# Transformer decoder layer with linear self-attention, cross-attention and an MLP

A Trainium2 kernel in raw Bass, and a series of changes to it. Each change is traced through the code, then its result is given.

The kernel runs sixteen groups `s`, each covering eight batches of 64 tokens, through linear self-attention, cross-attention, an MLP and layer norms. `act_program`, `dve_program` and `pool_program` walk the same `PLAN`, while PE issues the matmuls and SP issues DMAs. Each matmul result is given one of eight PSUM banks and a use number `n` by `uses`; the producer raises `full[b]`, the last reader raises `empty[b]`, and `start` waits for the n − 1 earlier releases. For the self-attention, PE's `broadcast` spreads the reciprocal denominators of batch pair `t` into bank `uses["bc", s, t]`, one 128-column block per head group `g_`. DVE multiplies `qT` by these blocks in place, and PE's `outp` then contracts `qT` with `Cb` on top of a matmul of `Dblk` and `nbeta`.

## The inputs

The reference program's inputs, by name, type and shape:

~~~text
x: float32 [128, 64, 128]
ctx_1024: float32 [128, 64, 128]
L0_attn_Wq: float32 [128, 1024]
L0_attn_bq: float32 [1024]
L0_attn_Wk: float32 [128, 1024]
L0_attn_bk: float32 [1024]
L0_attn_Wv: float32 [128, 1024]
L0_attn_bv: float32 [1024]
L0_attn_Wproj: float32 [1024, 128]
L0_attn_bproj: float32 [128]
L0_attn_wq_feat: float32 [64, 32]
L0_attn_wk_feat: float32 [64, 32]
L0_xattn_Wq: float32 [128, 128]
L0_xattn_bq: float32 [128]
L0_xattn_Wk: float32 [128, 128]
L0_xattn_bk: float32 [128]
L0_xattn_Wv: float32 [128, 128]
L0_xattn_bv: float32 [128]
L0_xattn_Wo: float32 [128, 128]
L0_xattn_bo: float32 [128]
L0_ffn_W_fc: float32 [512, 128]
L0_ffn_ln_w: float32 [512]
L0_ffn_ln_b: float32 [512]
L0_ffn_W_proj: float32 [128, 512]
~~~

## The kernel

This version passes the check below. Parts that the changes do not touch are left out, as marked.

~~~python
import numpy as np
import concourse.bass as bass
from concourse import mybir
from contextlib import ExitStack
NB = 128
T = 64
D = 128
NG = 16
H = 16
SMALL1 = (0, 64, 128, 136, 144, 176)
SMALL2 = (0, 128, 132, 260, 388, 516, 644, 772, 773, 774, 778, 781, 1293)
class Passed:
    def __init__(self, e):
        self.e, self.value = e, {}
    def wait_ge(self, sem, value):
        if self.value.get(sem.name, 0) < value:
            self.e.wait_ge(sem, value)
            self.value[sem.name] = value
WIDE = {"score": 4, "prob": 4, "bc": 4, "o": 4, "flip3": 2, "mh": 2}
BANKED = "k q ks dT bc g c o flip kproj vproj qproj score rows prob pv proj flip3 up turn down wq wk wb mh biasA bias2 nbeta gam bias3 sbar".split()
FILL = {("wk", 0, 0): 25, ("rows", 15, 0): 2}
WHOLE = "small1 small2 x1s flip3 ab1 ab2 st1 st2 st3 ap1 ap2 ap3 bias2 bias3".split()
HEAD = """
# ... lines 24 to 26 left out
PERIOD = """
# ... lines 28 to 31 left out
TAIL = """
# ... lines 33 to 42 left out
def step(word):
    word, _, lag = word.partition("@")
    on_act, word = word.endswith("+"), word.rstrip("+")
    name = word if word in WHOLE else word.rstrip("0123456789")
    return name, int(word[len(name):] or 0), int(lag or 0), on_act
# ... lines 48 to 58 left out
def decoder_kernel(nc, a, out):
    F32, F16, BF = mybir.dt.float32, mybir.dt.float16, mybir.dt.bfloat16
    ALU, ACT, AX = mybir.AluOpType, mybir.ActivationFunctionType, mybir.AxisListType
    SM = 8.0 ** -0.5
    GS = 2.0 ** -4
    two = range(2)
    with ExitStack() as ctx:
        def sb(name, cols, dt=F32, parts=128):
            return ctx.enter_context(nc.sbuf_tensor(name, [parts, cols], dt))
        def sem(name):
            return ctx.enter_context(nc.semaphore("s_" + name))
        PLAN = plan()
# ... lines 71 to 73 left out
        bank = [ctx.enter_context(nc.psum_tensor(f"bank{i}", [128, 512], F32)) for i in range(8)]
# ... lines 75 to 80 left out
        def filled(name, s, t=0):
            b, n = uses[name, s, t]
            return full[b], n
        def emptied(name, s, t=0):
            b, n = uses[name, s, t]
            return empty[b], n
# ... lines 87 to 140 left out
        s_xh, s_xl = sem("xh"), sem("xl")
        s_kown, s_Dv, s_Dblk, s_xb = sem("K_sums_placed"), sem("Dv"), sem("Dblk"), sem("xb")
        s_x1b, s_x2b = sem("x1_biased"), sem("x2_biased")
        s_qh, s_kh, s_rs = sem("Q_hi"), sem("K_hi"), sem("rs")
# ... lines 145 to 153 left out
        s_gs, s_gh, s_gl, s_gT = sem("g_scaled"), sem("g_hi"), sem("g_lo"), [sem(f"g{t}_transposed") for t in range(4)]
        by_head = "p (g n) -> p g n"
        s_st, s_mv, s_ve, s_rstd, s_ln = [{k: sem(f"ln{k}_{n}") for k in "1234"} for n in ("stats", "mean", "var_eps", "rstd", "done")]
        ZEROS = 6
        Kown = KSz[:, :].rearrange("p (u r) -> p u r", u=8)[:, :, 0:128].rearrange("p u (t c) -> p u t c", t=4)[:, :, :, 0:4]
        def tile(t, w=128):
            return slice(t * w, t * w + w)
        def pe_program(e):
            w = Passed(e)
            fills = dict(FILL)
            def start(name, s, t=0):
                b, n = uses[name, s, t]
                if n > 1:
                    w.wait_ge(empty[b], n - 1)
                for _ in range(fills.pop((name, s, t), 0)):
                    if s == 0:
                        w.wait_ge(s_const, 1)
                        e.matmul(bank[b][:, 0:256], ones16[:, 0:128], ones16, start=True, stop=True)
                    else:
                        e.matmul(bank[b][:, :], tpj[:, 0:128], tfc[:, :], start=True, stop=True)
                return bank[b], full[b]
# ... lines 175 to 200 left out
            def acc(name, lhs, rhs, row, n):
# ... lines 202 to 214 left out
                for c in range(n):
                    m = e.matmul(bk[:, 0:128], lhs[:, tile(c)], rhs[:, tile(c)], start=(c == 0), stop=(c == n - 1 and row is None))
                if row is not None:
                    m = e.matmul(bk[:, 0:128], ones[0:1, 0:128], row[0:1, :], start=False, stop=True)
                m.then_inc(done, 1)
            def gam():
                bk, done = start("gam", 0)
                w.wait_ge(s_rows, 4)
                e.matmul(bk[:, 0:2], ones[:, :], colsum[:, :], start=True, stop=True).then_inc(done, 1)
            def sbar():
                bk, done = start("sbar", 0)
                w.wait_ge(s_const, 4)
                for c in range(4):
                    m = e.matmul(bk[:, 0:128], ones[:, :], tmp[:, tile(c)], start=(c == 0), stop=(c == 3))
                m.then_inc(done, 1)
# ... lines 230 to 237 left out
                bk, done = start("q", s, g_)
                w.wait_ge(s_xl, s + 1)
                w.wait_ge(*emptied("wq", 0))
                e.matmul(bk[:, :], Wqf[0][:, tile(g_)], xh[s % 2][:, :], start=True, stop=False)
                e.matmul(bk[:, :], Wqf[0][:, tile(g_)], xl[s % 2][:, :], start=False, stop=False)
                e.matmul(bk[:, :], Wqf[1][:, tile(g_)], xh[s % 2][:, :], start=False, stop=True).then_inc(done, 1)
            def ksum(s):
                bk, done = start("ks", s)
                for t in range(4):
                    w.wait_ge(*emptied("k", s, t))
                for t in range(4):
                    by_col = kp[:, tile(t, 512)].rearrange("p (g j f) -> p g j f", g=4, j=4)
                    for j in range(4):
                        m = e.matmul(bk[32 * j:32 * j + 32, tile(t)], ind[:, :], by_col[:, :, j, :], start=True, stop=True)
                m.then_inc(done, 1)
            def denom(s):
                bk, done = start("dT", s)
                w.wait_ge(s_kown, s + 1)
                for g_ in range(4):
                    w.wait_ge(*emptied("q", s, g_))
                for u in range(8):
                    c, g_ = u // 4, u % 4
                    for t in range(4):
                        m = e.matmul(bk[32 * t:32 * t + 32, 0:64], KSz[:, tile(4 * u + t, 32)], qT[:, tile(8 * g_ + 2 * t + c, 64)],
                                     start=(u == 0), stop=(u == 7))
                m.then_inc(done, 1)
            def broadcast(s):
                for t in range(4):
                    start("bc", s, t)
                w.wait_ge(s_small2, 16)
                w.wait_ge(s_Dblk, s + 1)
                for g_ in range(4):
                    for t in range(4):
                        rows = slice(32 * t, 32 * t + 32)
                        m = e.matmul(bank[uses["bc", s, t][0]][:, tile(g_)], spr[rows, tile(g_)], Dblk[rows, :], start=True, stop=True)
                        if g_ == 3:
                            m.then_inc(filled("bc", s, t)[0], 1)
            def gmat(s, b):
                t, r0 = b // 2, 64 * (b % 2)
                bk, done = start("g", s, b)
                w.wait_ge(s_xs[s % 2], 16 * (s // 2 + 1))
                w.wait_ge(*emptied("k", s, t))
                e.matmul(bk[:, :], xs[s % 2][r0:r0 + 64, tile(t)], kp[r0:r0 + 64, tile(t, 512)], start=True, stop=True).then_inc(done, 1)
            def cmat(s, b):
                bk, done = start("c", s, b)
                if s == 0 and b == 0:
                    for i in range(4):
                        w.wait_ge(*emptied("mh", 0, i))
                w.wait_ge(*emptied("g", s, b))
                for g_ in range(4):
                    for G, M in ((Gh, Mh), (Gl, Mh), (Gh, Ml)):
                        for j in range(4):
                            hh = 4 * g_ + j
                            m = e.matmul(bk[32 * j:32 * j + 32, tile(g_)], G[b % 4][:, tile(hh, 32)], M[:, tile(hh)], start=(G is Gh and M is Mh), stop=(M is Ml))
                m.then_inc(done, 1)
            def outp(s):
                for t in range(4):
                    start("o", s, t)
                w.wait_ge(s_Dblk, s + 1)
                if s == 0:
                    w.wait_ge(*emptied("nbeta", 0))
                for t in range(4):
                    rows = slice(32 * t, 32 * t + 32)
                    e.matmul(bank[uses["o", s, t][0]][:, 0:128], Dblk[rows, :], nbeta[rows, :], start=True, stop=False)
                for t in range(4):
                    bk, done = bank[uses["o", s, t][0]], filled("o", s, t)[0]
                    w.wait_ge(*emptied("bc", s, t))
                    w.wait_ge(*emptied("c", s, 2 * t))
                    w.wait_ge(*emptied("c", s, 2 * t + 1))
                    for g_ in range(4):
                        for bb in two:
                            b = 2 * t + bb
                            m = e.matmul(bk[64 * bb:64 * bb + 64, 0:128], qT[:, tile(8 * g_ + b, 64)], Cb[b][:, tile(g_)], start=False, stop=(g_ == 3))
                    m.then_inc(done, 1)
            def flip(s):
                bk, done = start("flip", s)
                for t in range(4):
                    w.wait_ge(s_ln["1"], 4 * s + t + 1)
                    m = e.transpose(bk[:, tile(t)], x1[s % 2][:, tile(t)], ident[:, :])
                m.then_inc(done, 1)
            def kproj(s):
                bk, done = start("kproj", s)
                w.wait_ge(s_xwl, 1)
                w.wait_ge(s_cxl, s + 1)
                e.matmul(bk[:, :], xWkh[:, :], cxs[:, 0:512], start=True, stop=False)
                e.matmul(bk[:, :], xWkh[:, :], cxs[:, 512:1024], start=False, stop=False)
                e.matmul(bk[:, :], xWkl[:, :], cxs[:, 0:512], start=False, stop=True).then_inc(done, 1)
            def qproj(s):
                bk, done = start("qproj", s)
                if s in flipped:
                    w.wait_ge(*emptied("flip", s))
                    e.matmul(bk[:, :], xWq[:, :], x1T[:, :], start=True, stop=True).then_inc(done, 1)
                else:
                    w.wait_ge(s_xwl, 1)
# ... lines 332 to 344 left out
            def score(s, tp):
# ... lines 346 to 351 left out
                for t2 in two:
                    for g_ in range(4):
                        for j in range(4):
                            bk, done = start("score", s, 4 * tp + j)
                            rows = slice(32 * j, 32 * j + 31)
                            for bb in two:
                                b, k = 4 * tp + 2 * bb + t2, 4 * tp + 2 * t2 + bb
                                m = e.matmul(bk[64 * bb:64 * bb + 64, tile(4 * t2 + g_, 64)], Qp[p][rows, tile(8 * g_ + b, 64)],
                                             Kp[p][rows, tile(8 * g_ + k, 64)], start=True, stop=True)
                            if t2 == 1 and g_ == 3:
                                m.then_inc(done, 1)
            def rows(s):
                bk, done = start("rows", s)
                for i in range(8):
                    w.wait_ge(*emptied("score", s, i))
                e.transpose(bk[0:64, 0:128], mx[s % 2][:, :], ident[:, :]).then_inc(done, 1)
            def prob(s, tp):
# ... lines 369 to 372 left out
                for t2 in two:
                    for g_ in range(4):
                        for j in range(4):
                            bk, done = start("prob", s, 4 * tp + j)
                            rows = slice(32 * j, 32 * j + 32)
                            for bb in two:
                                b, k = 4 * tp + 2 * bb + t2, 4 * tp + 2 * t2 + bb
                                m = e.matmul(bk[64 * bb:64 * bb + 64, tile(4 * t2 + g_, 64)], Kp[p][rows, tile(8 * g_ + k, 64)],
                                             Qp[p][rows, tile(8 * g_ + b, 64)], start=True, stop=True)
                            if t2 == 1 and g_ == 3:
                                m.then_inc(done, 1)
            def pv(s, tp):
# ... lines 385 to 396 left out
            def proj(s, tp):
                bk, done = start("proj", s, tp)
                if s not in split:
                    w.wait_ge(s_cT, 2 * s + tp + 1)
                    for bb in two:
# ... lines 402 to 410 left out
            def flip3(s):
                for h in two:
                    bk, done = start("flip3", s, h)
                    for t in (2 * h, 2 * h + 1):
                        w.wait_ge(s_ln["2"], 4 * s + t + 1)
                        m = e.transpose(bk[:, tile(t % 2)], x2[s % 2][:, tile(t)], ident[:, :])
                    m.then_inc(done, 1)
            def up(s, t):
# ... lines 419 to 426 left out
            def turn(s, t):
                bk, done = start("turn", s, t)
                w.wait_ge(*emptied("up", s, t))
                for c in range(4):
                    m = e.transpose(bk[:, tile(c)], g[t][:, tile(c)], ident[:, :])
                m.then_inc(done, 1)
# ... lines 433 to 471 left out
        def act_program(e):
            w = Passed(e)
            def copy(name, s, t, dst, parts=128, cols=512, scale=1.0, shape=None):
                bk = bank[uses[name, s, t][0]][0:parts, 0:cols]
                w.wait_ge(*filled(name, s, t))
                src = bk if shape is None else bk.rearrange(shape, k=4)
                e.activation(dst, src, ACT.Copy, scale=scale).then_inc(emptied(name, s, t)[0], 1)
            def hi(name, dst):
                w.wait_ge(*filled(name, 0))
                e.activation(dst[:, :], bank[uses[name, 0, 0][0]][:, :], ACT.Copy).then_inc(s_hi[name], 1)
            def mh(c2):
                for c in range(2 * c2, 2 * c2 + 2):
                    o = Mh[:, :].rearrange("p (c k a n) -> p c k a n", c=2, k=4, a=2)[:, c // 2, :, c % 2, :]
                    w.wait_ge(*filled("mh", 0, c))
                    e.activation(o, bank[uses["mh", 0, c][0]][:, :].rearrange("p (k n) -> p k n", k=4), ACT.Copy, scale=1 / GS).then_inc(s_mhh, 1)
            def nbeta_():
                w.wait_ge(*filled("nbeta", 0))
                e.activation(nb, bank[uses["nbeta", 0, 0][0]][:, 0:128], ACT.Copy)
                copy("nbeta", 0, 0, nbeta[:, :], cols=128, scale=-1e-6)
            def kexp(s, t):
                w.wait_ge(*filled("k", s, t))
                if s > 0:
                    w.wait_ge(*filled("g", s - 1, 7))
                e.activation(kp[:, tile(t, 512)], bank[uses["k", s, t][0]][:, :], ACT.Exp).then_inc(emptied("k", s, t)[0], 1)
            def qexp(s, g_):
                w.wait_ge(*filled("q", s, g_))
                w.wait_ge(*emptied("wb", 0))
                if s > 0:
                    w.wait_ge(*filled("o", s - 1, 3))
                e.activation(qT[:, tile(g_, 512)], bank[uses["q", s, g_][0]][:, :], ACT.Exp, bias=qb[:, g_:g_ + 1]).then_inc(emptied("q", s, g_)[0], 1)
            def gmat(s, b):
                if b >= 4:
                    w.wait_ge(*filled("c", s, b - 4))
                elif s > 0:
                    w.wait_ge(*filled("c", s - 1, b + 4))
                w.wait_ge(*filled("g", s, b))
                e.activation(Gh[b % 4][:, :], bank[uses["g", s, b][0]][:, :], ACT.Copy, scale=GS).then_inc(s_gth, 1)
            def cmat(s, b):
                if s > 0:
                    w.wait_ge(*filled("o", s - 1, b // 2))
                copy("c", s, b, Cb[b][:, :])
            def xw():
                w.wait_ge(s_small2, 16)
                e.activation(xWh[:, :], xWall, ACT.Copy).then_inc(s_xwh, 1)
            def x1hi(s):
                w.wait_ge(s_ln["1"], 4 * s + 4)
                if s > 0:
                    w.wait_ge(s_x1T, 16 * s)
                e.activation(x1s[:, 0:512], x1[s % 2][:, :], ACT.Copy).then_inc(s_x1h, 1)
            def flip(s):
                if s > 0:
                    w.wait_ge(*filled("qproj", s - 1))
                copy("flip", s, 0, x1T[:, :])
            def kproj(s):
                w.wait_ge(s_small2, 16)
                if s > 0:
                    w.wait_ge(s_kp[(s - 1) % 2], 48 * ((s - 1) // 2 + 1))
                w.wait_ge(*filled("kproj", s))
                e.activation(Kh[:, :], bank[uses["kproj", s, 0][0]][:, :], ACT.Identity, bias=xbk[:, 0:1]).then_inc(s_kh, 1)
# ... lines 531 to 536 left out
            def vproj(s):
# ... lines 538 to 544 left out
                e.activation(V3[p][64:128, :, 9:17], b3[64:128], ACT.Copy).then_inc(emptied("vproj", s)[0], 1)
            def rows(s):
                if s > 1:
                    w.wait_ge(s_mrow[s % 2], 64 * (s // 2))
                copy("rows", s, 0, Mrow[s % 2][:, :], parts=64, cols=128, scale=-1.0 / 128)
            def prob(s, tp):
                w.wait_ge(*filled("prob", s, 4 * tp))
# ... lines 552 to 561 left out
            def chi(s, tp):
                w.wait_ge(s_cT, 2 * s + tp + 1)
                if s > 0:
                    w.wait_ge(*filled("proj", s - 1, tp))
                e.activation(cs[tp][:, 0:256], cT[tp][:, :], ACT.Copy).then_inc(s_ch, 1)
            def flip3(s):
                if s > 0:
                    w.wait_ge(*filled("up", s - 1, 3))
                for h in two:
                    w.wait_ge(*filled("flip3", s, h))
                    e.activation(x2T[:, tile(h, 256)], bank[uses["flip3", s, h][0]][:, 0:256], ACT.Copy).then_inc(s_x2hp, 1)
# ... lines 573 to 582 left out
            def turn(s, t):
                if s > 0:
                    w.wait_ge(*filled("down", s - 1, t))
                copy("turn", s, t, gT32[t][:, :])
# ... lines 587 to 593 left out
            for name, s, t, on_act in PLAN:
                if name == "wq":
                    hi("wq", Wqf[0])
                elif name == "wk":
                    hi("wk", Wkf[0])
                elif name == "xw":
                    xw()
                elif name == "cs":
                    chi(s, t)
                elif name == "x1s":
                    x1hi(s)
                elif name == "mh":
                    mh(t)
                elif name in ("biasA", "bias2", "bias3"):
                    copy(name, 0, 0, {"biasA": biasA, "bias2": bias2, "bias3": bias3}[name][:, :], cols=128)
                elif name == "sbar":
                    for k in ("wq", "wk", "wb"):
                        w.wait_ge(*emptied(k, 0))
                    copy("sbar", 0, 0, Sneg, cols=128, scale=-1.0)
                elif name == "nbeta":
                    nbeta_()
                elif name in ("kproj", "qproj", "vproj", "rows", "flip3"):
                    {"kproj": kproj, "qproj": qproj, "vproj": vproj, "rows": rows, "flip3": flip3}[name](s)
                elif name in ("k", "q", "g", "prob", "up", "gh"):
                    {"k": kexp, "q": qexp, "g": gmat, "prob": prob, "up": up, "gh": ghi}[name](s, t)
                elif on_act and name == "flip":
                    flip(s)
                elif on_act:
                    {"c": cmat, "turn": turn}[name](s, t)
        def dve_program(e):
            w = Passed(e)
            def constants_():
                e.memset(ones[:, :], 1.0).then_inc(s_const, 1)
                e.memset(mhalf[:, :], -0.5).then_inc(s_const, 1)
                e.memset(KSz[:, :], 0.0).then_inc(s_const, 1)
            def lo(name, dst):
                w.wait_ge(s_hi[name], 1)
                e.tensor_tensor(dst[1][:, :], bank[uses[name, 0, 0][0]][:, :], dst[0][:, :], ALU.subtract).then_inc(emptied(name, 0)[0], 1)
            def xw():
                w.wait_ge(s_xwh, 1)
                w.wait_ge(s_small2, 16)
                e.tensor_tensor(xWl[:, :], xWall, xWh[:, :], ALU.subtract).then_inc(s_xwl, 1)
            def mh(c2):
                for c in range(2 * c2, 2 * c2 + 2):
                    hi, lo_ = [v[:, :].rearrange("p (c k a n) -> p c k a n", c=2, k=4, a=2)[:, c // 2, :, c % 2, :] for v in (Mh, Ml)]
                    w.wait_ge(s_mhh, c + 1)
                    e.scalar_tensor_tensor(lo_, bank[uses["mh", 0, c][0]][:, :].rearrange("p (k n) -> p k n", k=4), 1 / GS, hi,
                                           ALU.mult, ALU.subtract).then_inc(emptied("mh", 0, c)[0], 1)
            def sel_():
                w.wait_ge(s_const, 1)
                w.wait_ge(s_small2, 16)
                e.tensor_scalar(sel, ones[:, :], bm[:, 2:3], None, ALU.mult).then_inc(s_sel, 1)
            def bias_cols():
                w.wait_ge(*filled("wb", 0))
                e.tensor_copy(qb[:, :], bank[uses["wb", 0, 0][0]][:, 0:4]).then_inc(emptied("wb", 0)[0], 1)
            def gam():
# ... lines 650 to 654 left out
                w.wait_ge(*filled("gam", 0))
                e.tensor_scalar(hg[:, 0:2], bk[:, 0:2], 1.0 / 65536, 1e-6, ALU.mult, ALU.add).then_inc(emptied("gam", 0)[0], 1)
                w.wait_ge(*emptied("gam", 0))
                e.tensor_scalar(hg[:, 2:4], hg[:, 0:2], -0.5, None, ALU.mult).then_inc(s_prep, 1)
                w.wait_ge(s_prep, 1)
                e.tensor_scalar(hg[:, 0:2], hg[:, 0:2], 0.5, None, ALU.mult).then_inc(s_rows, 1)
                for n, (W, dst) in enumerate(((Wfc, tfc), (Wpr, tpr))):
                    w.wait_ge(s_rows, 5 + n)
# ... lines 663 to 667 left out
                for c in range(4):
                    m = e.tensor_scalar(tmp[:, tile(c)], tpr[:, tile(c)], lnw[:, c:c + 1], None, ALU.mult)
                m.then_inc(s_const, 1)
            def ksum(s):
                w.wait_ge(*filled("ks", s))
                e.transpose(KS[:, :].rearrange("p (c g t) -> p t g c", c=32, g=4), bank[uses["ks", s, 0][0]][:, :]).then_inc(emptied("ks", s)[0], 1)
            def flip(s):
                if s > 0:
                    w.wait_ge(*filled("qproj", s - 1))
                w.wait_ge(*filled("flip", s))
                e.tensor_copy(x1T[:, :], bank[uses["flip", s, 0][0]][:, :]).then_inc(emptied("flip", s)[0], 1)
            def pv(s, tp):
                w.wait_ge(*filled("pv", s, tp))
                e.transpose(OT[tp][:, :].rearrange("p (q g m) -> p g q m", q=4, g=4), bank[uses["pv", s, tp][0]][:, :]).then_inc(emptied("pv", s, tp)[0], 1)
            def ksum_place(s):
                w.wait_ge(s_const, 3)
                w.wait_ge(s_small2, 16)
                if s > 0:
                    w.wait_ge(*filled("dT", s - 1))
                w.wait_ge(*emptied("ks", s))
                sums = KS[:, 0:32].rearrange("p (u t) -> p u t", u=8).unsqueeze(3).to_broadcast([128, 8, 4, 4])
                own = jm[:, :].unsqueeze(1).unsqueeze(1).to_broadcast([128, 8, 4, 4])
                e.tensor_tensor(Kown, sums, own, ALU.mult).then_inc(s_kown, 1)
            def denom(s):
                if s > 0:
                    w.wait_ge(s_Dv, s)
                w.wait_ge(*filled("dT", s))
                e.tensor_scalar(De[:, :], bank[uses["dT", s, 0][0]][:, 0:64], 1e-6, None, ALU.add).then_inc(emptied("dT", s)[0], 1)
                w.wait_ge(*emptied("dT", s))
                if s > 0:
                    w.wait_ge(s_Dblk, s)
                e.reciprocal(Dv[:, :], De[:, :]).then_inc(s_Dv, 1)
            def broadcast(s):
                for g_ in range(4):
                    w.wait_ge(*emptied("q", s, g_))
                for t in range(4):
                    v = qT[:, :].rearrange(by_head, g=4)[:, :, tile(t)]
                    w.wait_ge(*filled("bc", s, t))
                    e.tensor_tensor(v, v, bank[uses["bc", s, t][0]][:, :].rearrange(by_head, g=4), ALU.mult).then_inc(emptied("bc", s, t)[0], 1)
            def gmat(s, b):
                w.wait_ge(s_gth, 8 * s + b + 1)
                e.scalar_tensor_tensor(Gl[b % 4][:, :], bank[uses["g", s, b][0]][:, :], GS, Gh[b % 4][:, :],
                                       ALU.mult, ALU.subtract).then_inc(emptied("g", s, b)[0], 1)
            def cmat(s, b):
                if s > 0:
                    w.wait_ge(*filled("o", s - 1, b // 2))
                w.wait_ge(*filled("c", s, b))
                e.tensor_copy(Cb[b][:, :], bank[uses["c", s, b][0]][:, :]).then_inc(emptied("c", s, b)[0], 1)
            def outp(s):
                p = s % 2
                w.wait_ge(s_xb, s + 1)
                if s > 1:
                    w.wait_ge(*emptied("proj", s - 2, 1))
                for t in range(4):
                    w.wait_ge(*filled("o", s, t))
                    e.tensor_tensor(x1[p][:, tile(t)], bank[uses["o", s, t][0]][:, 0:128], xb[:, tile(t)], ALU.add).then_inc(emptied("o", s, t)[0], 1)
            def stats(k, s, x, ready):
                for t in range(4):
                    if k == "3" and s == NG - 1:
                        continue
                    w.wait_ge(*emptied(ready, s, t // 2 if ready == "proj" else t))
                    e.bn_stats(st[k][:, 6 * t:6 * t + 6], x[t]).then_inc(s_st[k], 1)
                w.wait_ge(s_st[k], 4 * s + 4)
                if s > 0:
                    w.wait_ge(s_rstd[k], s)
                if s > 0 and k == "4":
                    w.wait_ge(s_nr, s)
                for t in range(4):
                    e.bn_aggr(mv[k][:, 2 * t:2 * t + 2], st[k][:, 6 * t:6 * t + 6]).then_inc(s_mv[k], 1)
                w.wait_ge(s_mv[k], 4 * s + 4)
            def apply(k, s, x):
                w.wait_ge(s_rstd[k], s + 1)
                for t in range(4):
                    e.tensor_scalar(x[:, tile(t)], x[:, tile(t)], mv[k][:, 2 * t:2 * t + 1], rstd[k][:, t:t + 1], ALU.subtract, ALU.mult).then_inc(s_ln[k], 1)
            def qproj(s):
                w.wait_ge(s_qh, s + 1)
                e.scalar_tensor_tensor(Ql[:, :], bank[uses["qproj", s, 0][0]][:, :], xbq[:, 0:1], Qh[:, :],
                                       ALU.add, ALU.subtract).then_inc(emptied("qproj", s)[0], 1)
            def kproj(s):
                w.wait_ge(s_kh, s + 1)
                e.scalar_tensor_tensor(Kl[:, :], bank[uses["kproj", s, 0][0]][:, :], xbk[:, 0:1], Kh[:, :],
                                       ALU.add, ALU.subtract).then_inc(emptied("kproj", s)[0], 1)
            def score(s, tp):
                if s > 1:
                    w.wait_ge(*filled("rows", s - 2))
                for j in range(4):
                    i = 4 * tp + j
# ... lines 755 to 757 left out
            def oturn(s, tp):
# ... lines 759 to 764 left out
                own = b3[:, :, 0:18].rearrange("p m (b c) -> p m b c", b=2)[:, :, :, 0:8]
                e.tensor_tensor(cn[tp][:, :].rearrange("p (b m c) -> p m b c", b=2, m=16), own, r3.unsqueeze(3).to_broadcast([128, 16, 2, 8]), ALU.mult).then_inc(s_cn, 1)
                w.wait_ge(s_cn, n)
                if s > 0 and s - 1 not in split:
                    w.wait_ge(*filled("proj", s - 1, tp))
                elif s > 0:
                    w.wait_ge(s_cl, n - 2)
                e.transpose(cT[tp][:, :], cn[tp][:, :]).then_inc(s_cT, 1)
            def proj(s, tp):
# ... lines 774 to 777 left out
                w.wait_ge(*filled("proj", s, tp))
                e.tensor_tensor(x2[p][:, tile(tp, 256)], bank[uses["proj", s, tp][0]][:, 0:256], x1[s % 2][:, tile(tp, 256)], ALU.add).then_inc(emptied("proj", s, tp)[0], 1)
            def flip3(s):
                if s > 0:
                    w.wait_ge(*filled("up", s - 1, 3))
                for h in two:
                    w.wait_ge(s_x2hp, 2 * by_pe.index(s) + h + 1)
                    e.tensor_tensor(x2T[:, tile(2 + h, 256)], bank[uses["flip3", s, h][0]][:, 0:256], x2T[:, tile(h, 256)],
                                    ALU.subtract).then_inc(emptied("flip3", s, h)[0], 1)
            def stat(s):
                if s > 0:
                    w.wait_ge(*emptied("down", s - 1, 3))
                stats("4", s, [g[t][:, :] for t in range(4)], "up")
            def turn(s, t):
                if s > 0:
                    w.wait_ge(*filled("down", s - 1, t))
                w.wait_ge(*filled("turn", s, t))
                e.tensor_copy(gT32[t][:, :], bank[uses["turn", s, t][0]][:, :]).then_inc(emptied("turn", s, t)[0], 1)
            def last_down(s, t):
# ... lines 797 to 800 left out
                e.scalar_tensor_tensor(y, Sneg, mv["4"][:, 2 * t:2 * t + 1], bank[uses["down", s, t][0]][:, 0:128],
                                       ALU.mult, ALU.add).then_inc(emptied("down", s, t)[0], 1)
                w.wait_ge(s_rstd["4"], s + 1)
                w.wait_ge(s_x2b, s + 1)
                w.wait_ge(*emptied("down", s, t))
                e.scalar_tensor_tensor(y, y, rstd["4"][:, t:t + 1], x2[s % 2][:, tile(t)], ALU.mult, ALU.add).then_inc(s_ly, 1)
                w.wait_ge(s_ly, t + 1)
                e.bn_stats(st["3"][:, 6 * t:6 * t + 6], y).then_inc(s_st["3"], 1)
            def down(s, t):
# ... lines 810 to 817 left out
                w.wait_ge(*filled("down", s, t))
                e.scalar_tensor_tensor(yo[p][:, tile(t)], bank[uses["down", s, t][0]][:, 0:128], rstd["4"][:, t:t + 1], x2[p][:, tile(t)],
                                       ALU.mult, ALU.add).then_inc(emptied("down", s, t)[0], 1)
            constants_()
            for name, s, t, on_act in PLAN:
                if name == "wq":
                    lo("wq", Wqf)
                elif name == "wk":
                    lo("wk", Wkf)
                elif name == "wb":
                    bias_cols()
                elif name == "gam":
                    gam()
                elif name == "xw":
                    xw()
                elif name == "nbeta":
                    sel_()
                elif name == "mh":
                    mh(t)
                elif name == "g":
                    gmat(s, t)
                elif not on_act and name in ("ks", "flip"):
                    {"ks": ksum, "flip": flip}[name](s)
                elif name == "pv":
                    pv(s, t)
                elif not on_act and name in ("c", "turn"):
                    {"c": cmat, "turn": turn}[name](s, t)
                elif name == "qproj":
                    qproj(s)
                elif name == "kproj":
                    kproj(s)
                elif name in ("st1", "st2", "st3"):
                    x, ready = {"st1": (x1, "o"), "st2": (x2, "proj"), "st3": (yo, "down")}[name]
                    stats(name[2], s, [x[s % 2][:, tile(i)] for i in range(4)], ready)
                elif name in ("ap1", "ap2", "ap3"):
                    apply(name[2], s, {"ap1": x1, "ap2": x2, "ap3": yo}[name][s % 2])
                elif name == "flip3":
                    flip3(s)
                elif name == "stat":
                    stat(s)
                elif name in ("kst", "dT", "bc", "o"):
                    {"kst": ksum_place, "dT": denom, "bc": broadcast, "o": outp}[name](s)
                elif name in ("score", "oturn", "proj", "down"):
                    {"score": score, "oturn": oturn, "proj": proj, "down": down}[name](s, t)
        def pool_program(e):
            w = Passed(e)
            def zeros():
                for i in two:
                    n = 3 * i
                    w.wait_ge(s_zero, n)
                    e.memset(Vblk[i][:, :], 0.0).then_inc(s_zero, 1)
                    w.wait_ge(s_zero, n + 1)
                    e.memset(V3[i][0:64, :, 8:9], 1.0).then_inc(s_zero, 1)
                    w.wait_ge(s_zero, n + 2)
                    e.memset(V3[i][64:128, :, 17:18], 1.0).then_inc(s_zero, 1)
                w.wait_ge(s_zero, 6)
            def split(s):
                p = s % 2
                w.wait_ge(s_xT, 16 * (s + 1))
                if s > 1:
                    w.wait_ge(*filled("q", s - 2, 3))
                e.tensor_copy(xh[p][:, :], xT[:, :]).then_inc(s_xh, 1)
# ... lines 880 to 889 left out
            def addbias(dst, src, bias):
                return e.tensor_tensor(dst[:, :].rearrange("p (t d) -> p t d", t=4), src[:, :].rearrange("p (t d) -> p t d", t=4),
                                       bias[:, :].unsqueeze(1).to_broadcast([128, 4, 128]), ALU.add)
            def xbias(s):
                w.wait_ge(s_xs[s % 2], 16 * (s // 2 + 1))
                w.wait_ge(*emptied("biasA", 0))
                if s > 0:
                    w.wait_ge(*emptied("o", s - 1, 3))
                addbias(xb, xs[s % 2], biasA).then_inc(s_xb, 1)
            def denom(s):
                w.wait_ge(s_small2, 16)
                w.wait_ge(s_Dv, s + 1)
                if s > 0:
                    w.wait_ge(*filled("o", s - 1, 3))
                e.tensor_tensor(Dblk[:, :].rearrange("p (c n) -> p c n", c=2), Dv[:, :].unsqueeze(1).to_broadcast([128, 2, 64]),
                                bm[:, 0:2].unsqueeze(2).to_broadcast([128, 2, 64]), ALU.mult).then_inc(s_Dblk, 1)
            def root(k, s):
                w.wait_ge(s_mv[k], 4 * s + 4)
                e.tensor_scalar(ve[k][:, :], mv[k][:, 1::2], 1e-5, 1.0, ALU.add, ALU.mult).then_inc(s_ve[k], 1)
                w.wait_ge(s_ve[k], s + 1)
                w.wait_ge(s_const, 2)
                e.tensor_tensor(rstd[k][:, :], ve[k][:, :], mhalf[:, :], ALU.pow).then_inc(s_rstd[k], 1)
            def st(k, s):
                if s > 0:
                    w.wait_ge(s_ln[k], 4 * s)
                root(k, s)
            def x1lo(s):
                w.wait_ge(s_ln["1"], 4 * s + 4)
                w.wait_ge(s_x1h, s + 1)
                e.tensor_tensor(x1s[:, 512:1024], x1[s % 2][:, :], x1s[:, 0:512], ALU.subtract).then_inc(s_x1l, 1)
            def ab1(s):
                w.wait_ge(s_ln["1"], 4 * s + 4)
# ... lines 922 to 924 left out
                else:
                    w.wait_ge(s_x1l, s + 1)
                addbias(x1[s % 2], x1[s % 2], bias2).then_inc(s_x1b, 1)
            def ap2(s):
                x = x2[s % 2]
                w.wait_ge(s_ln["2"], 4 * s + 4)
                if s > 0:
# ... lines 932 to 935 left out
            def ab2(s):
# ... lines 937 to 941 left out
                w.wait_ge(*emptied("bias3", 0))
                addbias(x2[s % 2], x2[s % 2], bias3).then_inc(s_x2b, 1)
            def gscale(s, t):
                w.wait_ge(s_Wff, 32)
                w.wait_ge(s_st["4"], 4 * s + t + 1)
                e.tensor_tensor(g[t][:, :], g[t][:, :], lnr[:, :], ALU.mult).then_inc(s_gs, 1)
            def glo(s, t):
                w.wait_ge(s_gh, 4 * s + t + 1)
                w.wait_ge(s_gs, 4 * s + t + 1)
                e.tensor_tensor(gs[t % 2][:, 512:1024], g[t][:, :], gs[t % 2][:, 0:512], ALU.subtract).then_inc(s_gl, 1)
            def stat(s):
# ... lines 953 to 957 left out
                w.wait_ge(s_rstd["4"], s + 1)
                e.tensor_tensor(nr[:, :], mv["4"][:, 0::2], rstd["4"][:, :], ALU.mult).then_inc(s_nr, 1)
                w.wait_ge(s_nr, s + 1)
                w.wait_ge(*emptied("sbar", 0))
                w.wait_ge(s_x2b, s + 1)
                w.wait_ge(s_x2T, 16 * min(s + 1, NG - len(by_pe)))
                e.tensor_tensor(ms.rearrange("p (t d) -> p t d", t=4), Sneg.unsqueeze(1).to_broadcast([128, 4, 128]),
                                nr[:, :].unsqueeze(2).to_broadcast([128, 4, 128]), ALU.mult).then_inc(s_ms, 1)
                w.wait_ge(s_ms, s + 1)
                e.tensor_tensor(x2[s % 2][:, :], x2[s % 2][:, :], ms, ALU.add).then_inc(s_x2c, 1)
            def scaled(s):
                w.wait_ge(s_prep, 5)
                w.wait_ge(s_xl, s + 1)
                e.tensor_tensor(tpw[:, :].rearrange("p (c n) -> p c n", c=4), tpj[:, :].rearrange("p (c n) -> p c n", c=4),
                                lnw[:, :].unsqueeze(2).to_broadcast([128, 4, 128]), ALU.mult).then_inc(s_tpw, 1)
            def clo(s, tp):
                w.wait_ge(s_cT, 2 * s + tp + 1)
                w.wait_ge(s_ch, 2 * s + tp + 1)
                e.tensor_tensor(cs[tp][:, 256:512], cT[tp][:, :], cs[tp][:, 0:256], ALU.subtract).then_inc(s_cl, 1)
            for name, s, t, on_act in PLAN:
                if name == "zeros":
                    zeros()
# ... lines 980 to 987 left out
        def sp_program(e):
# ... lines 989 to 1015 left out
            def loadc(s):
                if s > 0:
                    w.wait_ge(s_cxl, s)
                e.dma_start(cxT[:, :], a["cxT"][s]).then_inc(s_cx, 16)
# ... lines 1020 to 1028 left out
            def spread(dst, r, src, done):
                e.dma_start(dst[r:128:4, :].rearrange("p (g n) -> p g n", g=4), src[:, :]).then_inc(done, 16)
# ... lines 1031 to 1039 left out
            def kpack(s):
# ... lines 1041 to 1047 left out
                spread(Kp[p], 2, Kl, s_kp[p])
            def rows(s):
                p = s % 2
                w.wait_ge(s_rest, 64)
                if s > 1:
                    w.wait_ge(*filled("prob", s - 2, 7))
                w.wait_ge(*emptied("rows", s))
                for t2 in two:
                    for bb in two:
                        to = Qp[p][31:128:32, :].rearrange("p (m b n) -> p m b n", m=8, b=4)[:, :, 2 * bb + t2, :]
                        e.dma_start(to, Mrow[p][tile(t2, 32), tile(bb, 64)]).then_inc(s_mrow[p], 16)
            def x1turn(s):
                w.wait_ge(s_x1l, s + 1)
                if s > 0:
                    w.wait_ge(*filled("qproj", s - 1))
                e.dma_start(x1h[:, :].rearrange("p (n c) -> p n c", n=8), x1s[:, :], transpose=True).then_inc(s_x1T, 16)
            def ap2(s):
                w.wait_ge(s_x2l, s + 1)
                if s > 0:
                    w.wait_ge(*filled("up", s - 1, 3))
                e.dma_start(x2T[:, :].rearrange("p (n c) -> p n c", n=8), x2s[:, :], transpose=True).then_inc(s_x2T, 16)
            def glo(s, t):
                w.wait_ge(s_gl, 4 * s + t + 1)
                if s > 0:
                    w.wait_ge(*filled("down", s - 1, t))
                e.dma_start(gT[t][:, :].rearrange("p (n c) -> p n c", n=8), gs[t % 2][:, :], transpose=True).then_inc(s_gT[t], 16)
            def ap3(s):
                p = s % 2
                if s == NG - 1:
# ... lines 1077 to 1100 left out
        def _(e):
            sp_program(e)
        @block.gpsimd
        def _(e):
            pool_program(e)
        @block.scalar
        def _(e):
            act_program(e)
        @block.vector
        def _(e):
            dve_program(e)
        @block.tensor
        def _(e):
            pe_program(e)
# ... lines 1115 to 1125 left out
def kernel(**inputs):
# ... lines 1127 to 1130 left out
    A = {}
# ... lines 1132 to 1134 left out
    def pairs(W):
        return W.reshape(8, 128, -1).transpose(1, 0, 2).reshape(128, -1)
    c = constants()
    WT = {k: pairs(w[f"L0_attn_W{k}"].T) for k in "qkv"}
# ... lines 1139 to 1164 left out
    for name, v in A.items():
        v = np.ascontiguousarray(v)
        arrays["in_" + name] = v
        aps[name] = nc.dram_tensor("in_" + name, v.shape, mybir.dt.from_np(v.dtype), kind="ExternalInput").ap()
    o = nc.dram_tensor("out_y", (NG, 128, 512), mybir.dt.float32, kind="ExternalOutput").ap()
# ... lines 1170 to 1174 left out
~~~

## The check

Each version is built for the chip and then run in the instruction-level simulator with its race detector on. The run must end, and the outputs must be finite and agree with the reference within bounds. A version can fail by a data race (a PSUM bank conflict among them), a semaphore race, a deadlock, NaN or inf, wrong values, a read of memory that it has not written, or a refusal by the build. The simulator fills memory that was never written with NaN and refuses most reads of bytes that still belong to an earlier tile.

## Change 1, to the kernel above

~~~diff
--- before.py
+++ after.py
@@ -262,16 +262,17 @@
                                      start=(u == 0), stop=(u == 7))
                 m.then_inc(done, 1)
             def broadcast(s):
-                for t in range(4):
-                    start("bc", s, t)
+                for g_ in range(4):
+                    start("bc", s, g_)
                 w.wait_ge(s_small2, 16)
                 w.wait_ge(s_Dblk, s + 1)
-                for g_ in range(4):
+                for r in range(4):
                     for t in range(4):
+                        g_ = (t + r) % 4
                         rows = slice(32 * t, 32 * t + 32)
-                        m = e.matmul(bank[uses["bc", s, t][0]][:, tile(g_)], spr[rows, tile(g_)], Dblk[rows, :], start=True, stop=True)
-                        if g_ == 3:
-                            m.then_inc(filled("bc", s, t)[0], 1)
+                        m = e.matmul(bank[uses["bc", s, g_][0]][:, tile(t)], spr[rows, tile(g_)], Dblk[rows, :], start=True, stop=True)
+                        if r == 3:
+                            m.then_inc(filled("bc", s, g_)[0], 1)
             def gmat(s, b):
                 t, r0 = b // 2, 64 * (b % 2)
                 bk, done = start("g", s, b)
@@ -299,9 +300,10 @@
                 for t in range(4):
                     rows = slice(32 * t, 32 * t + 32)
                     e.matmul(bank[uses["o", s, t][0]][:, 0:128], Dblk[rows, :], nbeta[rows, :], start=True, stop=False)
+                for g_ in range(4):
+                    w.wait_ge(*emptied("bc", s, g_))
                 for t in range(4):
                     bk, done = bank[uses["o", s, t][0]], filled("o", s, t)[0]
-                    w.wait_ge(*emptied("bc", s, t))
                     w.wait_ge(*emptied("c", s, 2 * t))
                     w.wait_ge(*emptied("c", s, 2 * t + 1))
                     for g_ in range(4):
@@ -699,11 +701,10 @@
                 e.reciprocal(Dv[:, :], De[:, :]).then_inc(s_Dv, 1)
             def broadcast(s):
                 for g_ in range(4):
+                    v = qT[:, tile(g_, 512)]
                     w.wait_ge(*emptied("q", s, g_))
-                for t in range(4):
-                    v = qT[:, :].rearrange(by_head, g=4)[:, :, tile(t)]
-                    w.wait_ge(*filled("bc", s, t))
-                    e.tensor_tensor(v, v, bank[uses["bc", s, t][0]][:, :].rearrange(by_head, g=4), ALU.mult).then_inc(emptied("bc", s, t)[0], 1)
+                    w.wait_ge(*filled("bc", s, g_))
+                    e.tensor_tensor(v, v, bank[uses["bc", s, g_][0]][:, :], ALU.mult).then_inc(emptied("bc", s, g_)[0], 1)
             def gmat(s, b):
                 w.wait_ge(s_gth, 8 * s + b + 1)
                 e.scalar_tensor_tensor(Gl[b % 4][:, :], bank[uses["g", s, b][0]][:, :], GS, Gh[b % 4][:, :],
~~~

The change groups the `bc` banks by `g_` instead of by `t` in both `broadcast` functions, rotates the matmul order, and makes `outp` wait for all four `bc` releases first. Two things are to be checked: whether matmuls from different `rows` slices into one `bc` bank are kept from colliding, and whether each `filled("bc", s, g_)` follows all four column tiles that the matching `qT` slice needs.

Matmul (r, t) reads `rows = slice(32 * t, 32 * t + 32)` and writes `tile(t)` of `bc` bank `g_ = (t + r) % 4` on all 128 partitions. Bank 1 is written from row slice 32 at r = 0, t = 1, and from row slice 0 at r = 1, t = 0, three matmuls later. Every wait stands ahead of the two loops, so nothing orders this pair. The Trainium skill's page "PSUM — Partial Sum Buffer" says that different row tiles of one tiling mode collide per bank and quadrant, so separate columns do not help, and that software must order them. Its page "TensorE: Matmul & The Clock Gate" puts starts of such tiles about 4 ns apart; 128 columns stream for 53 ns, so with no wait between them the two writes can overlap.

Bank 1 receives t = 1, 0, 3, 2 over r = 0 to 3. The increment sits on the r = 3 matmul, and matmuls complete in program order, so `filled("bc", s, g_)` does follow all four tiles. The unordered writes into one bank remain a data race.

Verdict: it fails with a data race.

Result: the version failed with a data race.

~~~text
PsumBankConflict: PSUM bank conflict (core 0): PE WRITE(bank6) and the earlier PE WRITE(bank6) both use PSUM bank 6, partitions 0-31, and nothing orders them: the earlier instruction is PE instruction #540 and engine PE is only synchronized with PE instructions through #392. PSUM collision: two Tensor Engine matmuls from different row tiles (stationary operands at SBUF partitions 32 and 0, tiling mode 32x128) write the same PSUM bank quadrant (partitions 0-127 and 0-127) without ordering. The PE array runs different row tiles of one tiling mode concurrently; on trn2 this is NRT error 1004 (PSUM_COLLISION) at 4 or more fp32 columns per matmul and silently wrong sums at 1-2 columns. Order the two with a semaphore wait, or put them on different banks. (neuron-cc's scheduler fences such pairs, in a pass concourse does not run; Tile serializes the accesses to each PSUM bank.)
[cut]
~~~

## Change 2, to the kernel above

~~~diff
--- before.py
+++ after.py
@@ -299,9 +299,10 @@
                 for t in range(4):
                     rows = slice(32 * t, 32 * t + 32)
                     e.matmul(bank[uses["o", s, t][0]][:, 0:128], Dblk[rows, :], nbeta[rows, :], start=True, stop=False)
+                for g_ in range(4):
+                    w.wait_ge(*emptied("bc", s, g_))
                 for t in range(4):
                     bk, done = bank[uses["o", s, t][0]], filled("o", s, t)[0]
-                    w.wait_ge(*emptied("bc", s, t))
                     w.wait_ge(*emptied("c", s, 2 * t))
                     w.wait_ge(*emptied("c", s, 2 * t + 1))
                     for g_ in range(4):
~~~

In the `pe_program` version of `outp`, the wait on `emptied("bc", s, t)` moves out of the per-`t` loop into a loop ahead of it that waits for all four. Two things are to be checked: whether every matmul reading `qT` still follows the `bc` releases of the columns it reads, and whether `dve_program` can make all four releases without anything the PE issues after these waits.

In `dve_program`, step `t` of `broadcast` multiplies `qT[:, :].rearrange(by_head, g=4)[:, :, tile(t)]`, which is columns 512·g_ + 128·t to 512·g_ + 128·t + 127 for all four `g_`, and then makes release `emptied("bc", s, t)`. The matmuls of `outp` read `qT[:, tile(8 * g_ + b, 64)]` with `b = 2 * t + bb`, the same columns. All four waits now precede the first of them, so each matmul follows the release of its own columns.

The version it starts from needs release 0 before its first `qT` matmul, so release 0 depends on none of those matmuls. DVE awaits all four `emptied("q", s, g_)` ahead of that first multiply. Releases 1 to 3 follow in the same call and add only `filled("bc", s, t)`, incremented by the same PE `broadcast` that fills bank 0. `start` has already waited for the n − 1 earlier releases of each bank, so one multiply brings each count to n. The waits close no circle.

Verdict: it passes the check.

Result: the version passed the check.

## Change 3, to the kernel above

~~~diff
--- before.py
+++ after.py
@@ -699,11 +699,10 @@
                 e.reciprocal(Dv[:, :], De[:, :]).then_inc(s_Dv, 1)
             def broadcast(s):
                 for g_ in range(4):
+                    v = qT[:, tile(g_, 512)]
                     w.wait_ge(*emptied("q", s, g_))
-                for t in range(4):
-                    v = qT[:, :].rearrange(by_head, g=4)[:, :, tile(t)]
-                    w.wait_ge(*filled("bc", s, t))
-                    e.tensor_tensor(v, v, bank[uses["bc", s, t][0]][:, :].rearrange(by_head, g=4), ALU.mult).then_inc(emptied("bc", s, t)[0], 1)
+                    w.wait_ge(*filled("bc", s, g_))
+                    e.tensor_tensor(v, v, bank[uses["bc", s, g_][0]][:, :], ALU.mult).then_inc(emptied("bc", s, g_)[0], 1)
             def gmat(s, b):
                 w.wait_ge(s_gth, 8 * s + b + 1)
                 e.scalar_tensor_tensor(Gl[b % 4][:, :], bank[uses["g", s, b][0]][:, :], GS, Gh[b % 4][:, :],
~~~

In `dve_program`, `broadcast` now multiplies one contiguous 512-column slice of `qT` per `g_` by bank `uses["bc", s, g_]`, in place of a strided slice per `t`. Two things are to be checked: whether the columns `pe_program` writes into each `bc` bank correspond to `qT[:, tile(g_, 512)]`, and whether `outp`'s wait on `emptied("bc", s, t)` covers every `qT` column its matmuls then read.

`pe_program` writes the product of `spr[rows, tile(g_)]` and `Dblk[rows, :]` into `bank[uses["bc", s, t][0]][:, tile(g_)]`. Rows 32·t to 32·t + 31 come from the part of `denom` that reads batches 2t and 2t + 1, so bank t, block g_ holds the factors of head group g_ for batch pair t. In `qT` those are columns 512·g_ + 128·t to 512·g_ + 128·t + 127. The new multiply pairs block j of `qT[:, tile(g_, 512)]` with block j of bank g_, which is the factor of head group j for batch pair g_. The indices are swapped: 4 of 16 blocks, those with j = g_, meet their own factor, and 12 meet another's.

At t = 0, `outp` waits for `emptied("bc", s, 0)`, which now follows only columns 0 to 511, yet it reads columns under all four `g_`. That wait alone no longer covers them; `outp` also waits for `emptied("c", s, 0)` and `emptied("c", s, 1)`, and whether these cover the rest depends on the order in `PLAN`, which is left out. The swap is made earlier, in the multiply itself, and stands under any order. In every group `s`, 12 of the 16 blocks are normalised by the wrong denominators, so the outputs are finite and wrong.

Verdict: it gives wrong values.

Result: the version gave wrong values.

~~~text
output 0 (128, 64, 128): relative error 1.461e-01 (under 2e-2 is asked for); farthest at (36, 7, 75): -2.1028995513916016 for -0.10865885764360428
~~~
